# Cross-attention mixer followed by a gated feed-forward with coded weights

A Trainium2 kernel in raw Bass, and a series of changes to it. Each change is traced through the code, then its result is given.

The kernel first runs a mixer over batches of `x` and `ctx`, four batches to a loop trip. While it does so, the gpsimd, scalar and vector engines decode the first two weight items, slice by slice, from `fcodes` and `fscales`. After that, weight items numbered from 2 pass through two slots of `codes`, `scales` and `w`: the sync engine loads them, the scalar engine evaluates eight lines per item, the vector engine merges the lines and multiplies by the scales, and the tensor engine computes gate and up products from high and low halves. A last phase multiplies the stored intermediate by the decoded down weights, adds `x1` and stores the output. The engines are ordered by hand with semaphores. Several of these start with a credit, added by memsets on the vector engine, that stands for items 0 and 1.

## The inputs

The reference program's inputs, by name, type and shape:

~~~text
x: float32 [16, 128, 1024]
ctx_4096: float32 [16, 128, 1024]
L0_ffn_gate_codes: int32 [2752, 1024]
L0_ffn_gate_scales: float32 [2752, 16]
L0_ffn_up_codes: int32 [2752, 1024]
L0_ffn_up_scales: float32 [2752, 16]
L0_ffn_down_codes: int32 [1024, 2752]
L0_ffn_down_scales: float32 [1024, 43]
~~~

## The kernel

This version passes the check below. Parts that the changes do not touch are left out, as marked.

~~~python
from contextlib import ExitStack
import concourse.bass as bass
from concourse import mybir
F32 = mybir.dt.float32
F32R = mybir.dt.float32r
I32 = mybir.dt.int32
BF16 = mybir.dt.bfloat16
ALU = mybir.AluOpType
ACT = mybir.ActivationFunctionType
AX = mybir.AxisListType
P = 128
HEADS = 8
BLOCK = 64
EPS = 1e-5
WIDE = 512
XS = 4
LR = 4
LINES = [(0.30380716919898987, 1.1266502141952515), (0.1301555633544922, 0.12570476531982422),
         (0.09966795146465302, 0.014562471769750118), (0.09105003625154495, 0.0),
         (0.08134990185499191, -0.0017696022987365723), (0.09180294722318649, -0.02929653413593769),
         (0.12190717458724976, -0.16882604360580444), (0.2770431637763977, -1.2163453102111816)]
CENTRE = 7.0
class Batch:
    def __init__(self, p, j):
        self.n = p * XS + j
        self.xslot, self.xround = j % XS, p + j // XS
        self.slot, self.round = j % 2, p * (XS // 2) + j // 2
class Steps:
    def __init__(self, sem):
        self.sem, self.base, self.local = sem, 0, 0
    def mark(self, ins):
        ins.then_inc(self.sem, 1)
        self.local += 1
        return self.base + self.local
    def enter(self, p, per, first=0):
        start = self.base + self.local - first * per
        self.base, self.local, self.start, self.per = p * per + start, 0, start, per
    def leave(self, end):
        assert self.local == self.per, (self.local, self.per)
        self.base, self.local = self.start + end * self.per, 0
def wait(eng, sem, value):
    if not (isinstance(value, int) and value <= 0):
        eng.wait_ge(sem, value)
def xattn_ffn(nc, x, ctx, gu_codes, gu_scales, d_codes, d_scales, out):
    B, C, N = x.shape
    T = B * C
    GU = gu_codes.shape[0]
    KT = d_codes.shape[0]
    HT = N // P
    TB = T // WIDE
    TT = T // P
    HALF = P // 2
    QT = WIDE // P
    FULL = KT - 1
    ITEM = HT * P
    assert C == P and ITEM == N and GU == 2 * FULL + 1 and N == 2 * WIDE and T == TB * WIDE
    assert QT == XS and B % XS == 0 and B >= 2 * XS and FULL % 2 == 1 and TB == 4
    NI = GU + KT
    x1_dram = nc.dram_tensor("x1_scratch", (B, P, N), F32).ap()
    wd_dram = nc.dram_tensor("wd_scratch", (KT, P, N), F32).ap()
    inter_dram = nc.dram_tensor("inter_scratch", (TT, P, KT, P), F32).ap()
    with ExitStack() as st:
        def sb(name, shape, dt):
            return st.enter_context(nc.sbuf_tensor(name, shape, dt))
        def sem(name):
            return st.enter_context(nc.semaphore(name))
        with nc.sbuf_tensor("early1", [P, 2 * HT * T], F32) as early1, nc.sbuf_tensor("early2", [P, 8 * ITEM], F32) as early2:
            pass
        R1 = sb("R1", [P, 2 * HT * T], F32R)
        R2 = sb("R2", [P, 8 * ITEM], F32R)
        F = sb("F", [P, 15 * N], F32)
        ident = sb("ident", [P, P], F32)
# ... lines 73 to 93 left out
        banks = [st.enter_context(nc.psum_tensor(f"bank{i}", [P, 2, WIDE], F32)) for i in range(4)]
        xh, xl = [R1[:, :].rearrange("p (b q t n) -> p b q t n", b=TB, q=2, t=HT)[:, :, q] for q in range(2)]
        wgu = R2[:, :].rearrange("p (s q g n) -> p s q g n", s=2, q=2, g=2)
        def f(i, n=1):
            return F[:, i * N:(i + n) * N]
        codes = [f(0).bitcast(I32), f(1).bitcast(I32)]
        scales = [f(2), f(3)]
        code7 = [f(4).bitcast(BF16)[:, s * N:(s + 1) * N] for s in range(2)]
        lines = [f(5 + i) for i in range(LR)]
# ... lines 103 to 114 left out
        SLICES = B // XS
        SL = N // SLICES
        assert 4 * N <= 2 * HT * WIDE and 7 * 2 * SL + SL <= 4 * ITEM
        at0 = 3 * 2 * HT * WIDE
        fcodes = early1[:, at0:at0 + 2 * N].bitcast(I32).rearrange("p (i n) -> p i n", i=2)
        fscales = early1[:, at0 + 2 * N:at0 + 4 * N].rearrange("p (i n) -> p i n", i=2)
        small = [early2[:, 4 * ITEM + i * 2 * SL:4 * ITEM + (i + 1) * 2 * SL].rearrange("p (i n) -> p i n", i=2) for i in range(7)]
        flines, flow, fhigh, fw = small[0:LR], small[LR], small[LR + 1], small[LR + 2]
        fcode7 = early2[:, 4 * ITEM + 14 * SL:4 * ITEM + 15 * SL].bitcast(BF16).rearrange("p (i n) -> p i n", i=2)
        HW = KT * WIDE
        IT = KT * P
        wdh, wdl = [R1[:, 0:2 * HW].rearrange("p (k q n) -> p k q n", k=KT, q=2)[:, :, q] for q in range(2)]
        WB = 2 * HT * WIDE // (2 * WIDE)
        ih = [R2[:, 0:IT], R1[:, 2 * HW:2 * HW + IT]]
        il = [R1[:, 2 * HW + IT:2 * HW + 2 * IT], R1[:, 2 * HW + 2 * IT:2 * HW + 3 * IT]]
        FS = 15
        rest = [IT, IT + WIDE, 5 * ITEM, 5 * ITEM + WIDE, 7 * ITEM, 7 * ITEM + WIDE, 4 * ITEM]
        stage = [F[:, k * WIDE:(k + 1) * WIDE] for k in range(FS)] + \
                [R2[:, a:a + WIDE].bitcast(F32) for a in rest]
# ... lines 134 to 136 left out
        yo = [F[:, free + (2 + s) * WIDE:free + (3 + s) * WIDE] for s in range(2)]
        assert 2 * HW + 3 * IT <= 2 * HT * T and IT + 2 * WIDE <= 4 * ITEM and FS + len(rest) == KT
        assert free >= 13 * N and free + 4 * WIDE <= 15 * N and IT <= 4 * ITEM
        GROUPS = [(0, 4), (4, 8), (8, 12), (12, FS), (FS, FS + 2), (FS + 2, FS + 4), (FS + 4, FS + 6), (FS + 6, KT)]
        consts_ready = sem("consts_ready")
# ... lines 142 to 154 left out
        x2_turned, xh_ready, xl_ready = sem("x2_turned"), sem("xh_ready"), sem("xl_ready")
        fcodes_in, fscales_in, fcode7_ready = sem("fcodes_in"), sem("fscales_in"), sem("fcode7_ready")
        fline_ready, fmerged, fsum_ready = sem("fline_ready"), sem("fmerged"), sem("fsum_ready")
        fw_ready, fwh_ready, fwl_ready = sem("fw_ready"), sem("fwh_ready"), sem("fwl_ready")
        codes_in = [sem(f"codes_in{s}") for s in range(2)]
        scales_in = [sem(f"scales_in{s}") for s in range(2)]
        code7_ready, line_ready, lines_merged = sem("code7_ready"), sem("line_ready"), sem("lines_merged")
        w_ready, wh_ready, wl_ready = sem("w_ready"), sem("wh_ready"), sem("wl_ready")
        wd_stored = [sem(f"wd_stored{s}") for s in range(2)]
        gate_done, up_done, silu_ready = sem("gate_done"), sem("up_done"), sem("silu_ready")
# ... lines 165 to 174 left out
        down_step, y_ready = sem("down_step"), sem("y_ready")
        y_stored = [sem(f"y_stored{s}") for s in range(2)]
        dve_step = sem("dve_step")
        pool_step = sem("pool_step")
        NCONST = 3
        LOOPS = B // XS - 1
        PAIRS = FULL // 2
        TILES = 2 * TT
        def batch(p, k, d):
            if isinstance(p, int) and not 0 <= p * XS + k - d < B:
                return None
            return Batch(p, k - d)
        def mixer(engine, turn, stages):
            for k in range(XS):
                turn(0, k)
            with engine.Fori(0, LOOPS) as p:
                for k in range(XS, 2 * XS):
                    turn(p, k)
            for k in range(XS, XS + stages - 1):
                turn(LOOPS, k)
        def tokens_of(v, b):
            cols = slice(b.xslot * P, (b.xslot + 1) * P)
            if isinstance(b.n, int):
                return v[:, b.xround, :, cols]
            return v[:, bass.ds(b.xround, 1), :, cols].rearrange("p o t n -> p (o t) n")
        def slice_at(p, k):
            g = p + k // XS
            return (None if isinstance(g, int) and g >= SLICES else g), k % XS
        def columns(v, g):
            return v[:, :, g * SL:(g + 1) * SL] if isinstance(g, int) else v[:, :, bass.ds(g * SL, SL)]
        block = st.enter_context(nc.Block())
        @block.sync
        def _(sp):
            def load_codes(slot, src):
                sp.dma_start(codes[slot], src).then_inc(codes_in[slot], 16)
            def load_scales(slot, src):
                sp.dma_start(scales[slot], src.unsqueeze(1).to_broadcast([2, BLOCK, ITEM])).then_inc(scales_in[slot], 16)
            def at(a, i):
                return a[i] if isinstance(i, int) else a[bass.ds(i, 1)].rearrange("o p n -> (o p) n")
            def load_item(n, slot, cod, scl, i):
                wait(sp, code7_ready, n - 1)
                load_codes(slot, at(cod, i))
                wait(sp, w_ready, n - 1)
                load_scales(slot, at(scl, i))
            def load_x(b):
                sp.dma_start(xs[b.xslot], at(x, b.n)).then_inc(x_in[b.xslot], 16)
            def load_ctx(b):
                sp.dma_start(cs[b.slot], at(ctx, b.n)).then_inc(ctx_in[b.slot], 16)
            def mixer_turn(p, k):
                b, old = batch(p, k, 0), batch(p, k, XS)
                if old:
                    sp.wait_ge(x1_ready, old.n + 1)
                if b and batch(p, k, 2):
                    load_x(b)
                    sp.wait_ge(ctx_turned, b.n - 1)
                    sp.wait_ge(expk_ready, b.n - 1)
                    load_ctx(b)
                if old:
                    sp.dma_start(at(x1_dram, old.n), x1[old.slot]).then_inc(x1_free[old.slot], 16)
            load_x(Batch(0, 0))
            load_ctx(Batch(0, 0))
            sp.dma_start(fcodes, gu_codes[0:2].rearrange("i p n -> p i n")).then_inc(fcodes_in, 16)
            load_x(Batch(0, 1))
            load_ctx(Batch(0, 1))
            for i in range(2):
                sp.dma_start(fscales[:, i, :], gu_scales[i].unsqueeze(1).to_broadcast([2, BLOCK, ITEM])).then_inc(fscales_in, 16)
            mixer(sp, mixer_turn, XS)
            load_codes(0, d_codes[0])
            sp.wait_ge(ctx_turned, B)
            sp.wait_ge(expk_ready, B)
            load_codes(1, gu_codes[2])
            sp.wait_ge(x1_free[0], 16 + B // 2 * 16)
            sp.wait_ge(x2_ready, B - 1)
            load_scales(0, d_scales[0])
            mixer_turn(LOOPS, 2 * XS - 1)
            sp.wait_ge(x1_free[1], 16 + B // 2 * 16)
            sp.wait_ge(x2_ready, B)
            load_scales(1, gu_scales[2])
            def store_block(c, tb, rows=None):
                s = tb % 2
                sp.wait_ge(blocks_done, c * TB + tb + 1 + TB)
                if rows is None:
                    dst = inter_dram[tb * QT:(tb + 1) * QT, :, bass.ds(c, 1), :].rearrange("q p o n -> p (q o) n")
                    sp.dma_start(dst, inter[s].rearrange("p (q n) -> p q n", q=QT)).then_inc(inter_stored[s], 16)
                    return
                for a in range(2):
                    dst = inter_dram[tb * QT:(tb + 1) * QT, a * HALF:(a + 1) * HALF, c, :].rearrange("q p n -> p q n")
                    sp.dma_start(dst, inter[s][0:HALF, :].rearrange("p (q n) -> p q n", q=QT)).then_inc(inter_stored[s], 16)
            def store_wd(c, par):
                sp.wait_ge(w_ready, c * 3 + 3)
                sp.dma_start(at(wd_dram, c), w[par]).then_inc(wd_stored[par], 16)
            with sp.Fori(0, PAIRS) as p:
                for j in range(2):
                    c = p * 2 + j
                    n = p * 6 + 2 + 3 * j
                    load_item(n + 2, j, gu_codes, gu_scales, c * 2 + 3)
                    store_wd(c, j)
                    store_block(c, 0)
                    load_item(n + 3, 1 - j, d_codes, d_scales, c + 1)
                    store_block(c, 1)
                    load_item(n + 4, j, gu_codes, gu_scales, c * 2 + 4)
                    store_block(c, 2)
                    store_block(c, 3)
            def load_stage(half, g):
                a, b = GROUPS[g]
                src = wd_dram[a:b, :, half * WIDE:(half + 1) * WIDE].rearrange("k p n -> p k n")
                if a < FS:
                    dst = F[:, a * WIDE:b * WIDE].rearrange("p (k n) -> p k n", n=WIDE)
                else:
                    r = rest[a - FS]
                    dst = R2[:, r:r + (b - a) * WIDE].bitcast(F32).rearrange("p (k n) -> p k n", n=WIDE)
                sp.dma_start(dst, src).then_inc(stage_in[g], 16)
            def load_tile(t, slot, half, cols=(0, KT)):
                g = t + half * TT
                wait(sp, il_ready, g - 1)
                a, b = cols
                dst = it[slot][:, a * P:b * P].rearrange("p (k n) -> p k n", n=P)
                src = inter_dram[t] if isinstance(t, int) else \
                    inter_dram[bass.ds(t, 1)].rearrange("o p k n -> (o p) k n")
                sp.dma_start(dst, src[:, a:b, :]).then_inc(inter_in[slot], 16)
            c = FULL - 1
            load_item(NI - 1, 0, d_codes, d_scales, KT - 1)
# ... lines 297 to 327 left out
            for t in range(2):
                sp.dma_start(it[t][:, FS * P:].rearrange("p (k n) -> p k n", n=P),
                             inter_dram[t, :, FS:, :]).then_inc(late_in[t], 16)
            def load_x1(t, slot, half):
                sp.dma_start(xo[slot], at(x1_dram, t)[:, half * WIDE:(half + 1) * WIDE]).then_inc(x1_in[slot], 16)
            def store_y(t, slot, half):
                sp.wait_ge(y_ready, t + half * TT + 1)
                sp.dma_start(at(out, t)[:, half * WIDE:(half + 1) * WIDE], yo[slot]).then_inc(y_stored[slot], 16)
            def tile_pair(q, half):
                for s in range(2):
                    t = q * 2 + s
                    load_tile(t, s, half)
                    store_y(t - 2, s, half)
                    load_x1(t, s, half)
            for half in range(2):
                for t in range(2):
                    if half:
                        load_tile(t, t, half)
                        store_y(TT - 2 + t, t, half - 1)
                    load_x1(t, t, half)
                tile_pair(1, half)
                if half == 0:
                    for g in range(len(GROUPS)):
                        load_stage(1, g)
                with sp.Fori(2, TT // 2) as q:
                    tile_pair(q, half)
            for s in range(2):
                store_y(TT - 2 + s, s, 1)
            for s in range(2):
                sp.wait_ge(y_stored[s], 16 * TT)
        @block.gpsimd
        def _(pool):
            own = Steps(pool_step)
            m = [own.mark(nc.gpsimd.memset(a, v)) for a, v in
                 ((ident[:, :], 0.0), (headmask[:, :], 1.0), (headsel[:, :], 1.0), (halfneg[:, :], -0.5), (one[:, :], 1.0), (eps[:, :], EPS))]
            pool.wait_ge(pool_step, m[-1])
            nc.gpsimd.affine_select(out=ident[:, :], in_=ident[:, :], compare_op=ALU.not_equal, fill=1.0, base=0,
                                    pattern=[[-1, P]], channel_multiplier=1).then_inc(consts_ready, 1)
            D = P // HEADS
            for a, cols in ((headmask[:, :].rearrange("p (h d) -> p h d", h=HEADS), D), (headsel[:, :].unsqueeze(2), 1)):
                k = own.mark(nc.gpsimd.affine_select(out=a, in_=a, compare_op=ALU.is_ge, fill=0.0, base=0,
                                                     pattern=[[-D, HEADS], [0, cols]], channel_multiplier=1))
                pool.wait_ge(pool_step, k)
                nc.gpsimd.affine_select(out=a, in_=a, compare_op=ALU.is_ge, fill=0.0, base=D - 1,
                                        pattern=[[D, HEADS], [0, cols]], channel_multiplier=-1).then_inc(consts_ready, 1)
            def inverse_root(mv_ready, n, dst, mid, src, mid_ready, ready):
                pool.wait_ge(mv_ready, n + 1)
                nc.gpsimd.tensor_tensor(mid, src, eps[:, :], ALU.add).then_inc(mid_ready, 1)
                pool.wait_ge(mid_ready, n + 1)
                nc.gpsimd.tensor_tensor(dst, mid, halfneg[:, :], ALU.pow).then_inc(ready, 1)
            def mixer_turn(p, k):
                a, b, c = batch(p, k, 0), batch(p, k, 3), batch(p, k, 1)
                g, j = slice_at(p, k)
                if a:
                    wait(pool, expq_ready, a.n)
                    inverse_root(mv_ready, a.n, rstd[:, :], veps[:, :], mv[:, 1:2], veps_ready, rstd_ready)
                if g is not None and j == XS - 1:
                    pool.wait_ge(fmerged, g * 6 + 6)
                    wait(pool, fwh_ready, g)
                    nc.gpsimd.tensor_tensor(fw, fhigh, flow, ALU.add).then_inc(fsum_ready, 1)
                if b:
                    wait(pool, x2_ready, b.n)
                    inverse_root(mv2_ready, b.n, rstd2[:, :], veps2[:, :], mv2[:, 1:2], veps2_ready, rstd2_ready)
                if g is not None and j == XS - 1:
                    pool.wait_ge(fscales_in, 32)
                    pool.wait_ge(fsum_ready, g + 1)
                    nc.gpsimd.tensor_tensor(fw, fw, columns(fscales, g), ALU.mult).then_inc(fw_ready, 1)
                if j == 0 and not (isinstance(p, int) and p * XS + k == 0):
                    h = p + k // XS - 1
                    pool.wait_ge(fwh_ready, h + 1)
                    nc.gpsimd.tensor_tensor(columns(wgu[:, 0, 1], h), fw, columns(wgu[:, 0, 0], h).bitcast(F32),
                                            ALU.subtract).then_inc(fwl_ready, 1)
                if c:
                    pool.wait_ge(rden_ready, c.n + 1)
                    wait(pool, rden_turned, c.n)
                    nc.gpsimd.tensor_tensor(rdenw.rearrange("p (t d) -> p t d", d=D),
                                            rden[:, :].unsqueeze(2).to_broadcast([P, HT * HEADS, D]),
                                            one[:, :].unsqueeze(2).to_broadcast([P, HT * HEADS, D]),
                                            ALU.mult).then_inc(rdenw_ready, 1)
            mixer(pool, mixer_turn, 4)
        def lines_of(act, n, s, middle=None):
            act.wait_ge(code7_ready, n + 1)
            for q in range(8):
                if q < LR:
                    wait(act, lines_merged, (n - 1) * 6 + [4, 4, 5, 6][q])
                else:
                    act.wait_ge(lines_merged, n * 6 + [1, 1, 2, 3][q - LR])
                slope, offset = LINES[q]
                nc.scalar.activation(lines[q % LR], code7[s], ACT.Copy, bias=offset, scale=slope).then_inc(line_ready, 1)
                if q == LR - 1 and middle:
                    middle()
        @block.scalar
        def _(act):
            def hi_of(n, s, c, g, par):
                act.wait_ge(w_ready, n + 1)
                wait(act, up_done, (c - 1) * TB)
                nc.scalar.activation(wgu[:, par, 0, g], w[s], ACT.Copy).then_inc(wh_ready, 1)
            def flines_of(g, qs):
                if 0 in qs:
                    act.wait_ge(fcodes_in, 16)
                    nc.scalar.activation(fcode7, columns(fcodes, g), ACT.Copy, bias=-CENTRE).then_inc(fcode7_ready, 1)
                act.wait_ge(fcode7_ready, g + 1)
                for q in qs:
                    wait(act, fmerged, (g - 1) * 6 + [4, 4, 5, 6][q] if q < LR else g * 6 + [1, 1, 2, 3][q - LR])
                    slope, offset = LINES[q]
                    nc.scalar.activation(flines[q % LR], fcode7, ACT.Copy, bias=offset, scale=slope).then_inc(fline_ready, 1)
# ... lines 434 to 464 left out
            def silu_of(c, tb):
                act.wait_ge(gate_done, c * TB + tb + 1)
                act.wait_ge(blocks_done, c * TB + tb - 1 + TB)
                nc.scalar.activation(silu[tb % 2], banks[tb][:, 0, :], ACT.Silu).then_inc(silu_ready, 1)
# ... lines 469 to 481 left out
            def last_turns():
                mixer_turn(LOOPS, XS + 1)
                mixer_turn(LOOPS, XS + 2)
            act.wait_ge(kv_done, B)
            act.wait_ge(rden_turned, B)
            lines_of(act, 2, 0, last_turns)
            chunk_pair(0, 1)
            with act.Fori(1, PAIRS) as p:
                chunk_pair(p)
            c = FULL - 1
# ... lines 492 to 499 left out
            def last_block(tb):
                s = tb % 2
                act.wait_ge(gate_done, FULL * TB + tb + 1)
                act.wait_ge(blocks_done, FULL * TB + tb - 1 + TB)
                nc.scalar.activation(silu[s][0:HALF, :], banks[tb][0:HALF, 0, :], ACT.Silu).then_inc(silu_ready, 1)
                act.wait_ge(inter_stored[s], 16 * (2 * FULL + 2 * (tb // 2)))
                nc.scalar.copy(inter[s][0:HALF, :], banks[tb][HALF:P, 0, :]).then_inc(up_copied, 1)
            def split_weights(half, a=0, b=KT):
                for k in range(a, b):
                    for g, (start, _) in enumerate(GROUPS):
                        if start == k:
                            act.wait_ge(stage_in[g], 16 * (half + 1))
                    if half:
                        act.wait_ge(down_step, KT * (TT - 1) + k + 1)
                    nc.scalar.copy(wdh[:, k, :], stage[k]).then_inc(wdh_ready, 1)
            def split_tile(g, slot, uses):
                act.wait_ge(inter_in[slot], uses)
                wait(act, down_step, (g - 1) * KT)
                nc.scalar.copy(ih[slot], it[slot]).then_inc(ih_ready, 1)
# ... lines 519 to 525 left out
            nc.scalar.copy(ih[0][:, 0:FS * P], it[0][:, 0:FS * P]).then_inc(ih_first, 1)
            last_block(3)
            split_weights(0, WB + WB // 2, FS)
            act.wait_ge(inter_in[1], 16)
            nc.scalar.copy(ih[1][:, 0:FS * P], it[1][:, 0:FS * P]).then_inc(ih_first, 1)
            split_weights(0, FS, KT)
            for t in range(2):
                act.wait_ge(late_in[t], 16)
                nc.scalar.copy(ih[t][:, FS * P:], it[t][:, FS * P:]).then_inc(ih_ready, 1)
            for half in range(2):
                g0, u0 = half * TT, 16 * half * TT // 2
                if half:
                    split_tile(g0, 0, u0 + 16)
                    split_weights(half)
                    split_tile(g0 + 1, 1, u0 + 16)
                with act.Fori(0, TT // 2 - 1) as q:
                    for s in range(2):
                        split_tile(q * 2 + (g0 + 2 + s), s, q * 16 + (u0 + 32))
        @block.vector
        def _(dve):
            own = Steps(dve_step)
            def after(token):
                dve.wait_ge(dve_step, token)
            for i in range(TB):
                nc.vector.memset(credit[:, i:i + 1], 0.0).then_inc(blocks_done, 1)
            for s in range(2):
                nc.vector.memset(credit[:, TB + s:TB + s + 1], 0.0).then_inc(x1_free[s], 16)
            def centre(s, uses):
                dve.wait_ge(codes_in[s], uses)
                nc.vector.tensor_scalar(code7[s], codes[s], CENTRE, None, ALU.subtract).then_inc(code7_ready, 1)
            def merge(n, s, uses, middle=None, w_free=None):
# ... lines 557 to 561 left out
                    dve.wait_ge(line_ready, n * 8 + q + 1)
                    dve.wait_ge(lines_merged, n * 6 + q - 1)
                    vt.tensor_tensor(low, low, at(q), ALU.min).then_inc(lines_merged, 1)
                if middle:
                    middle()
                dve.wait_ge(line_ready, n * 8 + 6)
                vt.tensor_tensor(high, at(4), at(5), ALU.max).then_inc(lines_merged, 1)
                for q in (6, 7):
                    dve.wait_ge(line_ready, n * 8 + q + 1)
                    dve.wait_ge(lines_merged, n * 6 + q - 2)
                    vt.tensor_tensor(high, high, at(q), ALU.max).then_inc(lines_merged, 1)
                if w_free:
                    dve.wait_ge(*w_free)
                dve.wait_ge(lines_merged, n * 6 + 6)
                after(own.mark(vt.scalar_tensor_tensor(w[s], high, 0.0, low, ALU.max, ALU.add)))
                dve.wait_ge(scales_in[s], uses)
                vt.tensor_tensor(w[s], w[s], scales[s], ALU.mult).then_inc(w_ready, 1)
            def lo_of(m, s, g, par):
                dve.wait_ge(wh_ready, m + 1)
                nc.vector.tensor_tensor(wgu[:, par, 1, g], w[s], wgu[:, par, 0, g].bitcast(F32), ALU.subtract).then_inc(wl_ready, 1)
            for i, (count, n) in enumerate(((code7_ready, 2), (line_ready, 16), (lines_merged, 12), (w_ready, 2), (wh_ready, 2),
                                            (wl_ready, 2), (codes_in[0], 16), (codes_in[1], 16), (scales_in[0], 16), (scales_in[1], 16))):
                nc.vector.memset(credit[:, TB + 2 + i:TB + 3 + i], 0.0).then_inc(count, n)
            def stats(src, bn_, mv_, ready):
                for i in range(2):
                    nc.vector.bn_stats(bn_[:, i, :], src[:, i * WIDE:(i + 1) * WIDE])
                dve.drain()
                nc.vector.bn_aggr(mv_[:, :], bn_[:, :, :].rearrange("p a n -> p (a n)")).then_inc(ready, 1)
            def fmerge(g, j, i):
                if g is None or j not in (1, 2):
                    return
                dst, op = (flow, ALU.min) if j == 1 else (fhigh, ALU.max)
                dve.wait_ge(fline_ready, g * 8 + (j - 1) * LR + i + 2)
                if i == 0:
                    wait(dve, fsum_ready, g)
                    m = nc.vector.scalar_tensor_tensor(dst, flines[0], 0.0, flines[1], op, op)
                else:
                    dve.wait_ge(fmerged, g * 6 + (j - 1) * 3 + i)
                    m = nc.vector.tensor_tensor(dst, dst, flines[i + 1], op)
                m.then_inc(fmerged, 1)
            def mixer_turn(p, k):
# ... lines 603 to 644 left out
            def block_out(c, tb):
                dve.wait_ge(silu_ready, c * TB + tb + 1)
                dve.wait_ge(up_done, c * TB + tb + 1)
                wait(dve, inter_stored[tb % 2], c * 32 + 16 * (tb // 2))
                nc.vector.tensor_tensor(inter[tb % 2], silu[tb % 2], banks[tb][:, 1, :], ALU.mult).then_inc(blocks_done, 1)
            centre(0, 32)
            mixer_turn(LOOPS, XS + 2)
            def chunk_pair(p):
                for j in range(2):
                    c = p * 2 + j
                    n = p * 6 + 2 + 3 * j
                    def uses(i):
                        return p * 48 + 16 * ((2 + 3 * j + i) // 2 + 1)
                    def after_low():
                        if isinstance(n, int) and n == 2:
                            mixer_turn(LOOPS, XS + 3)
                        centre(1 - j, uses(1))
                    def after_low_3():
                        dve.wait_ge(w_ready, n + 2)
                        lo_of(c * 2 + 2, 1 - j, 0, 1 - j)
                        centre(1 - j, uses(3))
                    merge(n, j, uses(0), after_low)
                    block_out(c, 0)
                    merge(n + 1, 1 - j, uses(1), lambda: centre(j, uses(2)))
                    block_out(c, 1)
                    merge(n + 2, j, uses(2), after_low_3, (wd_stored[j], p * 16 + 16))
                    dve.wait_ge(w_ready, n + 3)
                    lo_of(c * 2 + 3, j, 1, 1 - j)
                    block_out(c, 2)
                    block_out(c, 3)
            chunk_pair(0)
            with dve.Fori(1, PAIRS) as p:
                own.enter(p, 6, first=1)
                chunk_pair(p)
            own.leave(PAIRS)
            c = FULL - 1
            def loads(n):
                return 16 * (n // 2 + 1)
# ... lines 683 to 691 left out
            def last_block(tb):
                s = tb % 2
                dve.wait_ge(silu_ready, FULL * TB + tb + 1)
                dve.wait_ge(up_copied, tb + 1)
                nc.vector.tensor_tensor(inter[s][0:HALF, :], inter[s][0:HALF, :], silu[s][0:HALF, :], ALU.mult).then_inc(blocks_done, 1)
            def split_weights(half, a=0, b=KT):
                for k in range(a, b):
                    dve.wait_ge(wdh_ready, half * KT + k + 1)
                    nc.vector.tensor_tensor(wdl[:, k, :], stage[k], wdh[:, k, :].bitcast(F32), ALU.subtract).then_inc(wdl_ready, 1)
            def lo_of_tile(slot, a=0, b=FULL):
                cols = slice(a * P, b * P)
                return nc.vector.tensor_tensor(il[slot][:, cols], it[slot][:, cols], ih[slot].bitcast(F32)[:, cols], ALU.subtract)
            def lo_last(slot):
                h = ih[slot].bitcast(F32)
                nc.vector.tensor_tensor(ih[slot][HALF:P, FULL * P:], it[slot][HALF:P, FULL * P:], h[HALF:P, FULL * P:],
                                        ALU.subtract).then_inc(il_ready, 1)
            def split_tile(g, slot):
                dve.wait_ge(ih_ready, g + 1)
                lo_of_tile(slot)
                lo_last(slot)
            def tile_out(g, slot, uses):
                dve.wait_ge(down_step, (g + 1) * KT)
                dve.wait_ge(x1_in[slot], uses)
                wait(dve, y_stored[slot], uses - 16)
                nc.vector.tensor_tensor(yo[slot], xo[slot], banks[slot][:, 0, :], ALU.add).then_inc(y_ready, 1)
            for tb, (a, b) in enumerate(((0, WB // 2), (WB // 2, WB + WB // 2), (0, 0), (WB + WB // 2, FS))):
# ... lines 718 to 723 left out
            for half in range(2):
                g0 = half * TT
                if half:
                    split_tile(g0, 0)
                    split_weights(half)
                    tile_out(g0 - 1, 1, 16 * (TT // 2))
                    split_tile(g0 + 1, 1)
                else:
                    for t in range(2):
                        dve.wait_ge(ih_ready, t + 1)
                        lo_of_tile(t, FS)
                        lo_last(t)
                tile_out(g0, 0, 16 * (half * TT // 2 + 1))
                split_tile(g0 + 2, 0)
                tile_out(g0 + 1, 1, 16 * (half * TT // 2 + 1))
                with dve.Fori(0, TT // 2 - 2) as q:
                    for s in range(2):
                        g = q * 2 + (g0 + 3 + s)
                        split_tile(g, 1 - s)
                        tile_out(g - 1, s, q * 16 + 16 * (half * TT // 2 + 2))
                split_tile(g0 + TT - 1, 1)
                tile_out(g0 + TT - 2, 0, 16 * (half + 1) * TT // 2)
            tile_out(TILES - 1, 1, 16 * TT)
        @block.tensor
        def _(pe):
            def turn_tiles(dst, src):
                for t in range(HT):
                    i = pe.transpose(dst[:, t * P:(t + 1) * P], src[:, t * P:(t + 1) * P], ident[:, :])
                return i
            def mixer_turn(p, k):
# ... lines 754 to 791 left out
            mixer(pe, mixer_turn, 2)
            def products(dst, par, g, tb):
                for t in range(HT):
                    hi, lo = (wgu[:, par, q, g, t * P:(t + 1) * P] for q in range(2))
                    pe.matmul(dst, hi, xh[:, tb, t, :], start=(t == 0), stop=False)
                    pe.matmul(dst, hi, xl[:, tb, t, :], start=False, stop=False)
                    i = pe.matmul(dst, lo, xh[:, tb, t, :], start=False, stop=(t == HT - 1))
                return i
            def gate(c, par, tb):
                pe.wait_ge(blocks_done, c * TB + tb + 1)
                if tb == 0:
                    pe.wait_ge(wl_ready, c * 2 + 1)
                products(banks[tb][:, 0, :], par, 0, tb).then_inc(gate_done, 1)
            def up(c, par, tb):
                if tb == 0:
                    pe.wait_ge(wl_ready, c * 2 + 2)
                products(banks[tb][:, 1, :], par, 1, tb).then_inc(up_done, 1)
            def chunk(c, par, first=0):
                for tb in range(first, TB):
                    gate(c, par, tb)
                    up(c, par, tb)
            pe.wait_ge(xl_ready, QT)
            pe.wait_ge(expkT_ready, B)
            pe.wait_ge(fwl_ready, SLICES)
            gate(0, 0, 0)
            mixer_turn(LOOPS, XS + 1)
            up(0, 0, 0)
            pe.wait_ge(rden_ready, B)
# ... lines 820 to 822 left out
            chunk(0, 0, 1)
            with pe.Fori(0, PAIRS) as p:
                for j in range(2):
                    chunk(p * 2 + (1 + j), 1 - j)
            for tb in range(TB):
                pe.wait_ge(blocks_done, FULL * TB + tb + 1)
                pe.wait_ge(wl_ready, GU)
                products(banks[tb][:, 0, :], 1, 0, tb).then_inc(gate_done, 1)
            def tile(g, slot, half, first=False, k0=0):
                pe.wait_ge(il_ready, g + 1)
                wait(pe, y_ready, g - 1)
                dst = banks[slot][:, 0, :]
                for k in range(k0, KT):
                    if first:
                        pe.wait_ge(wdl_ready, half * KT + k + 1)
                    h, l = (v[slot][:, k * P:(k + 1) * P] for v in (ih, il))
                    if k < FULL:
                        pe.matmul(dst, h, wdh[:, k, :], start=(k == 0), stop=False)
                        pe.matmul(dst, h, wdl[:, k, :], start=False, stop=False)
                        i = pe.matmul(dst, l, wdh[:, k, :], start=False, stop=False)
                    else:
                        pe.matmul(dst, h, wdh[:, k, :], start=False, stop=False)
                        i = pe.matmul(dst, h, wdl[:, k, :], start=False, stop=True)
                    i.then_inc(down_step, k0 + 1 if k == k0 else 1)
            def first_part(t):
                dst, h, l = banks[t][:, 0, :], ih[t], il[t]
                pe.wait_ge(blocks_done, FULL * TB + TB + t + 1)
                pe.wait_ge(ih_first, t + 1)
                for k in range(FS):
                    if t == 0:
                        pe.wait_ge(wdl_ready, k + 1)
                    pe.matmul(dst, h[:, k * P:(k + 1) * P], wdh[:, k, :], start=(k == 0), stop=False)
                    pe.matmul(dst, h[:, k * P:(k + 1) * P], wdl[:, k, :], start=False, stop=False)
                pe.wait_ge(il_first, t + 1)
                for k in range(FS):
                    pe.matmul(dst, l[:, k * P:(k + 1) * P], wdh[:, k, :], start=False, stop=False)
# ... lines 859 to 870 left out
def kernel(x, ctx_4096, L0_ffn_gate_codes, L0_ffn_gate_scales, L0_ffn_up_codes, L0_ffn_up_scales,
# ... lines 872 to 876 left out
    I, H = L0_ffn_gate_codes.shape
    full, half = I // P, I % P
    def turned(codes, scales, a, b):
        c = np.asarray(codes)[a:b].T.reshape(H // P, P, b - a).transpose(1, 0, 2)
        s = np.asarray(scales)[a:b].T.reshape(H // P, 2, b - a).transpose(1, 0, 2)
        return c, s
# ... lines 883 to 899 left out
    for name, a in arrays.items():
        ins[f"in_{name}"] = np.ascontiguousarray(a)
        args.append(nc.dram_tensor(f"in_{name}", a.shape, mybir.dt.from_np(a.dtype), kind="ExternalInput").ap())
    out = nc.dram_tensor("out_y", x.shape, F32, kind="ExternalOutput").ap()
# ... lines 904 to 907 left out
~~~

## The check

Each version is built for the chip and then run in the instruction-level simulator with its race detector on. The run must end, and the outputs must be finite and agree with the reference within bounds. A version can fail by a data race (a PSUM bank conflict among them), a semaphore race, a deadlock, NaN or inf, wrong values, a read of memory that it has not written, or a refusal by the build. The simulator fills memory that was never written with NaN and refuses most reads of bytes that still belong to an earlier tile.

## Change 1, to the kernel above

~~~diff
--- before.py
+++ after.py
@@ -208,7 +208,9 @@
             def load_codes(slot, src):
                 sp.dma_start(codes[slot], src).then_inc(codes_in[slot], 16)
             def load_scales(slot, src):
-                sp.dma_start(scales[slot], src.unsqueeze(1).to_broadcast([2, BLOCK, ITEM])).then_inc(scales_in[slot], 16)
+                for h in range(2):
+                    sp.dma_start(scales[slot][h * BLOCK:(h + 1) * BLOCK, :],
+                                 src[h:h + 1, :].to_broadcast([BLOCK, ITEM])).then_inc(scales_in[slot], 16)
             def at(a, i):
                 return a[i] if isinstance(i, int) else a[bass.ds(i, 1)].rearrange("o p n -> (o p) n")
             def load_item(n, slot, cod, scl, i):
@@ -237,7 +239,9 @@
             load_x(Batch(0, 1))
             load_ctx(Batch(0, 1))
             for i in range(2):
-                sp.dma_start(fscales[:, i, :], gu_scales[i].unsqueeze(1).to_broadcast([2, BLOCK, ITEM])).then_inc(fscales_in, 16)
+                for h in range(2):
+                    sp.dma_start(fscales[h * BLOCK:(h + 1) * BLOCK, i, :],
+                                 gu_scales[i][h:h + 1, :].to_broadcast([BLOCK, ITEM])).then_inc(fscales_in, 16)
             mixer(sp, mixer_turn, XS)
             load_codes(0, d_codes[0])
             sp.wait_ge(ctx_turned, B)
@@ -389,7 +393,7 @@
                     wait(pool, x2_ready, b.n)
                     inverse_root(mv2_ready, b.n, rstd2[:, :], veps2[:, :], mv2[:, 1:2], veps2_ready, rstd2_ready)
                 if g is not None and j == XS - 1:
-                    pool.wait_ge(fscales_in, 32)
+                    pool.wait_ge(fscales_in, 64)
                     pool.wait_ge(fsum_ready, g + 1)
                     nc.gpsimd.tensor_tensor(fw, fw, columns(fscales, g), ALU.mult).then_inc(fw_ready, 1)
                 if j == 0 and not (isinstance(p, int) and p * XS + k == 0):
@@ -580,7 +584,7 @@
                 dve.wait_ge(wh_ready, m + 1)
                 nc.vector.tensor_tensor(wgu[:, par, 1, g], w[s], wgu[:, par, 0, g].bitcast(F32), ALU.subtract).then_inc(wl_ready, 1)
             for i, (count, n) in enumerate(((code7_ready, 2), (line_ready, 16), (lines_merged, 12), (w_ready, 2), (wh_ready, 2),
-                                            (wl_ready, 2), (codes_in[0], 16), (codes_in[1], 16), (scales_in[0], 16), (scales_in[1], 16))):
+                                            (wl_ready, 2), (codes_in[0], 16), (codes_in[1], 16), (scales_in[0], 32), (scales_in[1], 32))):
                 nc.vector.memset(credit[:, TB + 2 + i:TB + 3 + i], 0.0).then_inc(count, n)
             def stats(src, bn_, mv_, ready):
                 for i in range(2):
~~~

The broadcast loads of `scales` and `fscales` are each split into two 64-partition DMAs, and the `fscales_in` wait and the initial `scales_in` credits are doubled. Two things are to be checked: whether the `fscales_in` wait of 64 covers every DMA that fills `fscales`, and whether the `scales_in[s]` wait in `merge` passes only once both halves of that item's scales have landed.

`fscales` has two rows, and for each row the loop `for h in range(2)` issues two DMAs that end in `.then_inc(fscales_in, 16)`. Four DMAs add 4 × 16 = 64. `pool.wait_ge(fscales_in, 64)` needs the full 16 of every one of them, and it stands before the multiply by `columns(fscales, g)`. This place holds.

`load_scales` adds 2 × 16 = 32 to `scales_in[slot]` for each item, and the vector engine's memsets add a credit of 32 to each slot beforehand. The first merge in `chunk_pair(0)` has `n` = 2 and slot 0, and its `uses(0)` is 16 * (2 // 2 + 1) = 32. `dve.wait_ge(scales_in[s], uses)` therefore asks for 32, which the credit supplies alone.

The waits just before it, on `lines_merged` and `dve_step`, count merging steps of the vector engine and not these DMAs. `vt.tensor_tensor(w[s], w[s], scales[s], ALU.mult)` can thus read `scales[0]` while the two DMAs from `d_scales[0]` are still writing it, or before they start.

Verdict: it fails with a data race.

Result: the version failed with a data race.

~~~text
RaceCondition: Single-core race (core 0)
READ(F) without proper synchronization with prior op WRITE(F) that updates scales_in0 to 48, but this READ only waited on scales_in0 >= 0. The prior op is SDMA packets on HWDGE queue of SP (qSPDynamicHW) engines 0,1,2,3,4,5,6,7,8,9,10,11,12,13,14,15 (#54 on engine 0).
Prior Instruction I-160 :  SP DMACopy wait:S[x2_ready]>=15 out=[dt.float32@F_set+2048:[[15360, 64], [1, 1024]]] in=[dt.float32@in_d_scales_set:[[0, 64], [1, 1024]]] queue=qSPDynamicHW mode=Copy oob_is_err=True cce_op=AluOpType.bypass single_packet=False ant_dge_precooked=False  update:S[scales_in0]+=16
[cut]
~~~

## Change 2, to the kernel above

~~~diff
--- before.py
+++ after.py
@@ -208,7 +208,9 @@
             def load_codes(slot, src):
                 sp.dma_start(codes[slot], src).then_inc(codes_in[slot], 16)
             def load_scales(slot, src):
-                sp.dma_start(scales[slot], src.unsqueeze(1).to_broadcast([2, BLOCK, ITEM])).then_inc(scales_in[slot], 16)
+                for h in range(2):
+                    sp.dma_start(scales[slot][h * BLOCK:(h + 1) * BLOCK, :],
+                                 src[h:h + 1, :].to_broadcast([BLOCK, ITEM])).then_inc(scales_in[slot], 16)
             def at(a, i):
                 return a[i] if isinstance(i, int) else a[bass.ds(i, 1)].rearrange("o p n -> (o p) n")
             def load_item(n, slot, cod, scl, i):
@@ -237,7 +239,9 @@
             load_x(Batch(0, 1))
             load_ctx(Batch(0, 1))
             for i in range(2):
-                sp.dma_start(fscales[:, i, :], gu_scales[i].unsqueeze(1).to_broadcast([2, BLOCK, ITEM])).then_inc(fscales_in, 16)
+                for h in range(2):
+                    sp.dma_start(fscales[h * BLOCK:(h + 1) * BLOCK, i, :],
+                                 gu_scales[i][h:h + 1, :].to_broadcast([BLOCK, ITEM])).then_inc(fscales_in, 16)
             mixer(sp, mixer_turn, XS)
             load_codes(0, d_codes[0])
             sp.wait_ge(ctx_turned, B)
@@ -389,7 +393,7 @@
                     wait(pool, x2_ready, b.n)
                     inverse_root(mv2_ready, b.n, rstd2[:, :], veps2[:, :], mv2[:, 1:2], veps2_ready, rstd2_ready)
                 if g is not None and j == XS - 1:
-                    pool.wait_ge(fscales_in, 32)
+                    pool.wait_ge(fscales_in, 64)
                     pool.wait_ge(fsum_ready, g + 1)
                     nc.gpsimd.tensor_tensor(fw, fw, columns(fscales, g), ALU.mult).then_inc(fw_ready, 1)
                 if j == 0 and not (isinstance(p, int) and p * XS + k == 0):
@@ -574,13 +578,13 @@
                     dve.wait_ge(*w_free)
                 dve.wait_ge(lines_merged, n * 6 + 6)
                 after(own.mark(vt.scalar_tensor_tensor(w[s], high, 0.0, low, ALU.max, ALU.add)))
-                dve.wait_ge(scales_in[s], uses)
+                dve.wait_ge(scales_in[s], uses * 2)
                 vt.tensor_tensor(w[s], w[s], scales[s], ALU.mult).then_inc(w_ready, 1)
             def lo_of(m, s, g, par):
                 dve.wait_ge(wh_ready, m + 1)
                 nc.vector.tensor_tensor(wgu[:, par, 1, g], w[s], wgu[:, par, 0, g].bitcast(F32), ALU.subtract).then_inc(wl_ready, 1)
             for i, (count, n) in enumerate(((code7_ready, 2), (line_ready, 16), (lines_merged, 12), (w_ready, 2), (wh_ready, 2),
-                                            (wl_ready, 2), (codes_in[0], 16), (codes_in[1], 16), (scales_in[0], 16), (scales_in[1], 16))):
+                                            (wl_ready, 2), (codes_in[0], 16), (codes_in[1], 16), (scales_in[0], 32), (scales_in[1], 32))):
                 nc.vector.memset(credit[:, TB + 2 + i:TB + 3 + i], 0.0).then_inc(count, n)
             def stats(src, bn_, mv_, ready):
                 for i in range(2):
~~~

Each broadcast load of `scales` and `fscales` becomes two 64-partition DMAs, and the waits and credits on `scales_in` and `fscales_in` are doubled. Two things are to be checked: whether `uses * 2` in `merge` equals the credit plus both halves of every load up to that item, and whether the `fscales_in` wait of 64 equals the total of the DMAs that fill `fscales`.

Item `n` uses slot `n` % 2, and items 0 and 1 are stood for by the credit, now 32 per slot. Up to item `n` a slot receives `n` // 2 loads, each of two DMAs adding 16, so `scales_in[s]` reaches 32 + 32 × (`n` // 2). `uses` is 16 × (`n` // 2 + 1), and `uses * 2` is the same sum: 64 for item 2, 96 for item 5. The Trainium skill's page on DMA says that data has landed only at a DMA's full 16, and this wait needs the full 16 of all. A later load cannot fill the count: in `load_item`, `wait(sp, w_ready, n - 1)` precedes `load_scales` for item `n`, and with its credit of 2 `w_ready` reaches `n` - 1 only at the multiply of item `n` - 2, the slot's previous reader.

`fscales` is filled by two rows times two halves, four DMAs of 16. Partitions 0 to 63 take `gu_scales[i][0:1, :]` and 64 to 127 take `gu_scales[i][1:2, :]`. Their total is 64, exactly what `pool.wait_ge(fscales_in, 64)` asks before the multiply.

Verdict: it passes the check.

Result: the version passed the check.

## Change 3, to the kernel above

~~~diff
--- before.py
+++ after.py
@@ -389,7 +389,7 @@
                     wait(pool, x2_ready, b.n)
                     inverse_root(mv2_ready, b.n, rstd2[:, :], veps2[:, :], mv2[:, 1:2], veps2_ready, rstd2_ready)
                 if g is not None and j == XS - 1:
-                    pool.wait_ge(fscales_in, 32)
+                    pool.wait_ge(fscales_in, 64)
                     pool.wait_ge(fsum_ready, g + 1)
                     nc.gpsimd.tensor_tensor(fw, fw, columns(fscales, g), ALU.mult).then_inc(fw_ready, 1)
                 if j == 0 and not (isinstance(p, int) and p * XS + k == 0):
~~~

The gpsimd engine's wait on `fscales_in`, before it multiplies `fw` by a slice of `fscales`, goes from 32 to 64. Two things are to be checked: whether both `fscales` rows have landed when the multiply reads them, and whether the DMAs that increment `fscales_in` bring it to 64, so that `fw_ready` is signalled.

The sync engine fills `fscales` in `for i in range(2)`, one DMA per row, each ending in `.then_inc(fscales_in, 16)`. Both rows complete make 32. A wait for 64 asks for more than that, so the multiply cannot read a row that has not landed.

The loop runs once, before `mixer(sp, mixer_turn, XS)`, and brings `fscales_in` to 32. The vector engine's credit list, printed in full, names `scales_in[0]` and `scales_in[1]` but not `fscales_in`. The gpsimd engine first meets the wait in `turn(0, 3)`, where `g` = 0 and `j` = `XS - 1`. It stops there with `fscales_in` at 32 against 64.

Its later work is behind that wait. `fw_ready` stays at 0, since the multiply that adds 1 is next. `rdenw_ready` stays at 2, from turns 1 and 2. `rstd_ready` stays at 4, from batches 0 to 3, so batch 4 never gets its inverse root. `fwl_ready` stays at 0, so `pe.wait_ge(fwl_ready, SLICES)` could not pass either. Both DMAs have already run, and the program cannot end.

Verdict: it deadlocks.

Result: the version deadlocked.

~~~text
DeadlockException: Deadlock detected!
simulate(): machine quiescent with 8 timeline(s) still parked — deadlock:
  The program has branches, so an instruction said to be still to come may never run.
  Core 0: PL is stuck at I-614 (EventSemaphore, just before kernel.py:394): fscales_in (Sem139) is 32 and must be >= 64. Everything found on this core that adds to it has run; SP I-58 (DMACopy, kernel.py:240) is the last in program order.
  Core 0: DVE is stuck at I-1792 (TensorScalarPtr, kernel.py:616): rstd_ready (Sem112) is 4 and must be >= 5. PL I-634 (TensorTensor, kernel.py:377) would add 1, but comes 9 instructions after I-614, where PL is stuck; 3 more instructions would add to it.
[cut]
~~~

## Change 4, to the kernel above

~~~diff
--- before.py
+++ after.py
@@ -208,7 +208,9 @@
             def load_codes(slot, src):
                 sp.dma_start(codes[slot], src).then_inc(codes_in[slot], 16)
             def load_scales(slot, src):
-                sp.dma_start(scales[slot], src.unsqueeze(1).to_broadcast([2, BLOCK, ITEM])).then_inc(scales_in[slot], 16)
+                for h in range(2):
+                    sp.dma_start(scales[slot][h * BLOCK:(h + 1) * BLOCK, :],
+                                 src[h:h + 1, :].to_broadcast([BLOCK, ITEM])).then_inc(scales_in[slot], 16)
             def at(a, i):
                 return a[i] if isinstance(i, int) else a[bass.ds(i, 1)].rearrange("o p n -> (o p) n")
             def load_item(n, slot, cod, scl, i):
~~~

`load_scales` now issues two 64-partition broadcast DMAs in place of one, each adding 16 to `scales_in[slot]`, while waits and credits stay as they were. Two things are to be checked: whether the `scales_in[s]` wait in `merge` passes only once both halves of that item's scales have landed, and whether the two DMAs write the same partitions from the same source rows as the single one.

Each item now brings two DMAs of 16 to `scales_in[slot]`, and each slot starts from a credit of 16. For item `n` = 2 in slot 0 the count goes from 16 to 32 with one DMA's worth and to 48 with both. `uses(0)` is 16 * (2 // 2 + 1) = 32, so `dve.wait_ge(scales_in[s], uses)` needs only 16 increments out of 32. The Trainium skill's page on DMA states that each engine posts its own +1 and that two DMAs in flight on one semaphore fill the count together. The wait can be met by the first half or with increments of the second, and it does not tell which bytes landed. The multiply after it reads all 128 partitions of `scales[0]`.

The former load broadcast to `[2, BLOCK, ITEM]`, giving partition h × 64 + b row h of `src`. The new loop writes `scales[slot][h * BLOCK:(h + 1) * BLOCK, :]` from `src[h:h + 1, :]`, the same partitions from the same rows. This place holds.

The count is what breaks: the wait on `scales_in[0]` for 32 has two DMAs that can satisfy it, and half of the scales can be missing.

Verdict: it fails with a semaphore race.

Result: the version failed with a semaphore race.

~~~text
SemaphoreRace: DVE (I-2125) waits for semaphore $149 scales_in0 >= 32, which can be met by SP (I-158) (incremented it to 32) and also by SP (I-159) (incremented it to 48): on hardware the wait may pass after either.
~~~

## Change 5, on top of change 2

~~~diff
--- before.py
+++ after.py
@@ -393,7 +393,7 @@
                     wait(pool, x2_ready, b.n)
                     inverse_root(mv2_ready, b.n, rstd2[:, :], veps2[:, :], mv2[:, 1:2], veps2_ready, rstd2_ready)
                 if g is not None and j == XS - 1:
-                    pool.wait_ge(fscales_in, 64)
+                    pool.wait_ge(fscales_in, 32)
                     pool.wait_ge(fsum_ready, g + 1)
                     nc.gpsimd.tensor_tensor(fw, fw, columns(fscales, g), ALU.mult).then_inc(fw_ready, 1)
                 if j == 0 and not (isinstance(p, int) and p * XS + k == 0):
@@ -578,13 +578,13 @@
                     dve.wait_ge(*w_free)
                 dve.wait_ge(lines_merged, n * 6 + 6)
                 after(own.mark(vt.scalar_tensor_tensor(w[s], high, 0.0, low, ALU.max, ALU.add)))
-                dve.wait_ge(scales_in[s], uses * 2)
+                dve.wait_ge(scales_in[s], uses)
                 vt.tensor_tensor(w[s], w[s], scales[s], ALU.mult).then_inc(w_ready, 1)
             def lo_of(m, s, g, par):
                 dve.wait_ge(wh_ready, m + 1)
                 nc.vector.tensor_tensor(wgu[:, par, 1, g], w[s], wgu[:, par, 0, g].bitcast(F32), ALU.subtract).then_inc(wl_ready, 1)
             for i, (count, n) in enumerate(((code7_ready, 2), (line_ready, 16), (lines_merged, 12), (w_ready, 2), (wh_ready, 2),
-                                            (wl_ready, 2), (codes_in[0], 16), (codes_in[1], 16), (scales_in[0], 32), (scales_in[1], 32))):
+                                            (wl_ready, 2), (codes_in[0], 16), (codes_in[1], 16), (scales_in[0], 16), (scales_in[1], 16))):
                 nc.vector.memset(credit[:, TB + 2 + i:TB + 3 + i], 0.0).then_inc(count, n)
             def stats(src, bn_, mv_, ready):
                 for i in range(2):
~~~

With the scale loads still split into two DMAs each, the `fscales_in` wait returns to 32, the `merge` wait to `uses`, and the `scales_in` credits to 16. Two things are to be checked: whether the `scales_in[s]` wait in `merge` passes only after both halves of that item's scales have landed, and whether the `fscales_in` wait passes only after all of `fscales` has landed.

`load_scales` still issues two DMAs per item, each adding 16, while the credit per slot is 16. The first merge in `chunk_pair(0)` is item `n` = 2 in slot 0, where `uses(0)` = 16 * (2 // 2 + 1) = 32. The count is 16 before the load, 32 after one DMA's worth and 48 after both. `dve.wait_ge(scales_in[s], uses)` asks for 32, and both DMAs sit on the SP queue with no wait between them. By the Trainium skill's page on DMA, engines post their increments independently, so 16 more can come from either half or from a mixture. The multiply reads 128 partitions of `scales[0]` while one 64-partition half can still be in flight.

`fscales` is filled by four DMAs of 16, 64 in all, and `pool.wait_ge(fscales_in, 32)` asks for half of that. Taken alone, this wait does not cover all of `fscales`.

The outcome does not rest on it: whatever else orders the gpsimd multiply, the wait on `scales_in[0]` for 32 can be met by either of two DMAs.

Verdict: it fails with a semaphore race.

Result: the version failed with a semaphore race.

~~~text
SemaphoreRace: DVE (I-2127) waits for semaphore $149 scales_in0 >= 32, which can be met by SP (I-160) (incremented it to 32) and also by SP (I-161) (incremented it to 48): on hardware the wait may pass after either.
~~~
